# Rebalancing the recurrence's side work across scan steps: output-weight setup, bias addition, router logits and row scatters

A Trainium2 kernel in raw Bass, reviewed for correctness before it was run.

## The reference

~~~python
import numpy as np
import jax
import jax.numpy as jnp
def _softmax(x, axis=-1):
    return jax.nn.softmax(x, axis=axis)
def _gelu(x):
    return jax.nn.gelu(x, approximate=True)
def _silu(x):
    return jax.nn.silu(x)
def _sigmoid(x):
    return jax.nn.sigmoid(x)
def _layernorm(x, axis=-1, eps=1e-05):
    m = jnp.mean(x, axis=axis, keepdims=True)
    v = jnp.var(x, axis=axis, keepdims=True)
    return (x - m) / jnp.sqrt(v + eps)
def _scatter_add(tgt, idx, src, axis=0):
    return tgt.at[idx].add(src)
def _segment_sum(src, seg, n):
    return jax.ops.segment_sum(src, seg, n)
kernel_name = 'mk_perceiver_d1_seqx_r2_c810ee'
def setup_inputs(seed: int=0):
    np.random.seed(seed)
    _w = jnp.asarray
    def _rec_inputs():
        import jax
        import jax.numpy as jnp
        _rk = jax.random.key(seed)
        x = 7.22e-05 + 1 * jax.random.normal(jax.random.fold_in(_rk, 1), (32, 64, 512), jnp.float32)
        _lenS = 64 - jax.random.randint(jax.random.fold_in(_rk, 7), (32,), 0, max(1, 64 // 4) + 1, jnp.int32)
        _lenS2 = 1601 - jax.random.randint(jax.random.fold_in(_rk, 8), (32,), 0, max(1, 1601 // 4) + 1, jnp.int32)
        _ctx_1024P = jax.random.normal(jax.random.fold_in(_rk, 11), (32, 16, 512), jnp.float32)
        _ctx_1024c = jax.random.dirichlet(jax.random.fold_in(_rk, 511), 0.3 * jnp.ones((16,), jnp.float32), (32, 1601))
        _ctx_1024t = jnp.einsum('bsk,bkd->bsd', _ctx_1024c, _ctx_1024P)
        _ctx_1024t = _ctx_1024t * jax.lax.rsqrt(jnp.mean(jnp.square(_ctx_1024t)) + 1e-12) * 0.953939
        ctx_1024 = -0.000514642 + 1.00011 * (_ctx_1024t + 0.3 * jax.random.normal(jax.random.fold_in(_rk, 611), (32, 1601, 512), jnp.float32))
        return (x, ctx_1024)
    x, ctx_1024 = _rec_inputs()
    def _L0_xattn_setup():
        import jax, jax.numpy as jnp
        import numpy as np
        B, L_ENC, L_DEC, D = (16, 256, 128, 512)
        key = jax.random.key(seed)
        k1, k2, k3, k4, k5, k6 = jax.random.split(key, 6)
        encoder_hc = jax.random.normal(k1, (B, L_ENC, D), dtype=jnp.float32)
        decoder_hq = jax.random.normal(k2, (B, L_DEC, D), dtype=jnp.float32)
        w_sim = jax.random.normal(k3, (3 * D,), dtype=jnp.float32) * 0.02
        b_sim = jax.random.normal(k4, (1,), dtype=jnp.float32) * 0.02
        W_qv = jax.random.normal(k5, (4 * D, D), dtype=jnp.float32) * 0.02
        b_qv = jax.random.normal(k6, (D,), dtype=jnp.float32) * 0.02
        return {'encoder_hc': encoder_hc, 'decoder_hq': decoder_hq, 'w_sim': w_sim, 'b_sim': b_sim, 'W_qv': W_qv, 'b_qv': b_qv}
    _L0_xattn_all = _L0_xattn_setup()
    _L0_xattn_in = {k: v for k, v in _L0_xattn_all.items() if k in ('w_sim', 'b_sim', 'W_qv', 'b_qv')}
    del _L0_xattn_all
    def _L0_attn_setup():
        import jax, jax.numpy as jnp
        import numpy as np
        B, L, D = (8, 2048, 512)
        EPS = 1e-05
        key = jax.random.key(seed)
        ks = jax.random.split(key, 8)
        s = 0.02
        return {'x': jax.random.normal(ks[0], (B, L, D), dtype=jnp.float32), 'decay': jnp.full((D,), 0.9, dtype=jnp.float32), 'Wr': jax.random.normal(ks[1], (D, D), dtype=jnp.float32) * s, 'br': jnp.zeros((D,), dtype=jnp.float32), 'Wg': jax.random.normal(ks[2], (D, D), dtype=jnp.float32) * s, 'bg': jnp.zeros((D,), dtype=jnp.float32), 'Wo': jax.random.normal(ks[3], (D, D), dtype=jnp.float32) * s, 'bo': jnp.zeros((D,), dtype=jnp.float32), 'ln_w': jnp.ones((D,), dtype=jnp.float32), 'ln_b': jnp.zeros((D,), dtype=jnp.float32)}
    _L0_attn_all = _L0_attn_setup()
    _L0_attn_in = {k: v for k, v in _L0_attn_all.items() if k in ('decay', 'Wr', 'br', 'Wg', 'bg', 'Wo', 'bo', 'ln_w', 'ln_b')}
    del _L0_attn_all
    def _L0_ffn_setup():
        import jax, jax.numpy as jnp
        import numpy as np
        EPS = 1e-09
        key = jax.random.key(seed)
        k1, k2, k3, k4 = jax.random.split(key, 4)
        B, T, H, D, E = (2, 1024, 512, 512, 8)
        x = jax.random.normal(k1, (B, T, H), dtype=jnp.float32)
        gate_w = jax.random.normal(k2, (E, H), dtype=jnp.float32) * 0.02
        gate_up_proj = jax.random.normal(k3, (E, H, 2 * D), dtype=jnp.float32) * 0.02
        down_proj = jax.random.normal(k4, (E, D, H), dtype=jnp.float32) * 0.02
        return {'x': x, 'gate_w': gate_w, 'gate_up_proj': gate_up_proj, 'down_proj': down_proj}
    _L0_ffn_all = _L0_ffn_setup()
    _L0_ffn_in = {k: v for k, v in _L0_ffn_all.items() if k in ('gate_w', 'gate_up_proj', 'down_proj')}
    del _L0_ffn_all
    return {'x': x, 'ctx_1024': ctx_1024, 'L0_xattn_w_sim': _L0_xattn_in['w_sim'], 'L0_xattn_b_sim': _L0_xattn_in['b_sim'], 'L0_xattn_W_qv': _L0_xattn_in['W_qv'], 'L0_xattn_b_qv': _L0_xattn_in['b_qv'], 'L0_attn_decay': _L0_attn_in['decay'], 'L0_attn_Wr': _L0_attn_in['Wr'], 'L0_attn_br': _L0_attn_in['br'], 'L0_attn_Wg': _L0_attn_in['Wg'], 'L0_attn_bg': _L0_attn_in['bg'], 'L0_attn_Wo': _L0_attn_in['Wo'], 'L0_attn_bo': _L0_attn_in['bo'], 'L0_attn_ln_w': _L0_attn_in['ln_w'], 'L0_attn_ln_b': _L0_attn_in['ln_b'], 'L0_ffn_gate_w': _L0_ffn_in['gate_w'], 'L0_ffn_gate_up_proj': _L0_ffn_in['gate_up_proj'], 'L0_ffn_down_proj': _L0_ffn_in['down_proj']}
def reference(x, ctx_1024, L0_xattn_w_sim, L0_xattn_b_sim, L0_xattn_W_qv, L0_xattn_b_qv, L0_attn_decay, L0_attn_Wr, L0_attn_br, L0_attn_Wg, L0_attn_bg, L0_attn_Wo, L0_attn_bo, L0_attn_ln_w, L0_attn_ln_b, L0_ffn_gate_w, L0_ffn_gate_up_proj, L0_ffn_down_proj):
    import jax
    import jax.numpy as jnp
    def _L0_xattn_ref(encoder_hc, decoder_hq, w_sim, b_sim, W_qv, b_qv):
        import jax, jax.numpy as jnp
        import numpy as np
        B, L_ENC, L_DEC, D = (16, 256, 128, 512)
        d = encoder_hc.shape[-1]
        w1, w2, w3 = (w_sim[:d], w_sim[d:2 * d], w_sim[2 * d:])
        Sim = (encoder_hc @ w1)[:, :, None] + (decoder_hq @ w2)[:, None, :] + jnp.einsum('bid,bjd->bij', encoder_hc * w3, decoder_hq) + b_sim[0]
        A = jax.nn.softmax(Sim, axis=2)
        hq_hat = jnp.einsum('bij,bjd->bid', A, decoder_hq)
        Batt = jax.nn.softmax(jnp.max(Sim, axis=2), axis=1)
        hc_bar = jnp.einsum('bi,bid->bd', Batt, encoder_hc)[:, None, :]
        hc_hat = jnp.broadcast_to(hc_bar, encoder_hc.shape)
        feats = jnp.concatenate([encoder_hc, hq_hat, encoder_hc * hq_hat, encoder_hc * hc_hat], axis=-1)
        hcq = feats @ W_qv + b_qv
        return hcq
    def _L0_attn_ref(x, decay, Wr, br, Wg, bg, Wo, bo, ln_w, ln_b):
        import jax, jax.numpy as jnp
        import numpy as np
        B, L, D = (8, 2048, 512)
        EPS = 1e-05
        b, l, d = x.shape
        decay_factor = jax.nn.sigmoid(decay)
        one_minus = 1.0 - decay_factor
        z = jax.nn.sigmoid(jnp.einsum('bld,ed->ble', x, Wg) + bg)
        x_t_first = jnp.moveaxis(x, 1, 0)
        z_t_first = jnp.moveaxis(z, 1, 0)
        def step(h, inp):
            x_t, z_t = inp
            pred_x = h @ Wr.T + br
            error = x_t - pred_x
            h_new = decay_factor * h + one_minus * (z_t * error)
            return (h_new, h_new)
        h0 = jnp.zeros((b, d), dtype=x.dtype)
        _, ys = jax.lax.scan(step, h0, (x_t_first, z_t_first))
        y = jnp.moveaxis(ys, 0, 1)
        mean = jnp.mean(y, axis=-1, keepdims=True)
        var = jnp.mean(jnp.square(y - mean), axis=-1, keepdims=True)
        y = (y - mean) * jax.lax.rsqrt(var + EPS) * ln_w + ln_b
        return jnp.einsum('bld,ed->ble', y, Wo) + bo
    def _L0_ffn_ref(x, gate_w, gate_up_proj, down_proj):
        import jax, jax.numpy as jnp
        import numpy as np
        EPS = 1e-09
        B, T, H = x.shape
        E = gate_w.shape[0]
        top_k = 2
        hidden = x.reshape(-1, H)
        router_logits = hidden @ gate_w.T
        routing_weights = jax.nn.softmax(router_logits.astype(jnp.float32), axis=-1)
        topk_weights, topk_indices = jax.lax.top_k(routing_weights, top_k)
        topk_weights = topk_weights / (jnp.sum(topk_weights, axis=-1, keepdims=True) + EPS)
        N = hidden.shape[0]
        routed = jnp.zeros((N, E), dtype=router_logits.dtype)
        rows = jnp.arange(N)[:, None]
        routed = routed.at[rows, topk_indices].set(topk_weights.astype(router_logits.dtype))
        routed = routed / (jnp.sum(routed, axis=-1, keepdims=True) + EPS)
        routed = routed.astype(hidden.dtype)
        gate_up = jnp.einsum('th,ehq->teq', hidden, gate_up_proj)
        gate, up = jnp.split(gate_up, 2, axis=-1)
        expert_outputs = jnp.einsum('teq,eqh->teh', jax.nn.silu(gate) * up, down_proj)
        out = jnp.sum(expert_outputs * routed[:, :, None], axis=1)
        return out.reshape(B, T, H)
    x = x + _L0_xattn_ref(_layernorm(x, axis=-1), ctx_1024, L0_xattn_w_sim, L0_xattn_b_sim, L0_xattn_W_qv, L0_xattn_b_qv)
    x = x + _L0_attn_ref(_layernorm(x, axis=-1), L0_attn_decay, L0_attn_Wr, L0_attn_br, L0_attn_Wg, L0_attn_bg, L0_attn_Wo, L0_attn_bo, L0_attn_ln_w, L0_attn_ln_b)
    x = x + _L0_ffn_ref(_layernorm(x, axis=-1), L0_ffn_gate_w, L0_ffn_gate_up_proj, L0_ffn_down_proj)
    return x
_drawn_inputs = setup_inputs
def setup_inputs(seed=0):
    import zlib
    import numpy as np
    out = dict(_drawn_inputs(seed))
    spreads = {'L0_attn_decay': (0.8999999761581421, 0.2),
     'L0_attn_br': (0.0, 0.1),
     'L0_attn_bg': (0.0, 0.437),
     'L0_attn_bo': (0.0, 0.1),
     'L0_attn_ln_w': (1.0, 0.2),
     'L0_attn_ln_b': (0.0, 0.1)}
    factors = {}
    for name, (base, spread) in spreads.items():
        noise = np.random.default_rng([zlib.crc32(name.encode()), seed]).standard_normal(out[name].shape)
        drawn = base * np.exp(spread * noise) if base else spread * noise
        out[name] = jnp.asarray(drawn.astype(out[name].dtype))
    for name, factor in factors.items():
        out[name] = (out[name] * factor).astype(out[name].dtype)
    return out
~~~

## The kernel before

This version passed the check below.

Parts that the change does not touch are left out, as marked.

~~~python
from contextlib import ExitStack
import concourse.bass as bass
from concourse import mybir
F32 = mybir.dt.float32
F32R = mybir.dt.float32r
BF16 = mybir.dt.bfloat16
I32 = mybir.dt.int32
U32 = mybir.dt.uint32
ALU = mybir.AluOpType
ACT = mybir.ActivationFunctionType
AX = mybir.AxisListType
P = 128
LN_EPS = 1e-5
class Shapes:
    def __init__(self, x, ctx, gate_w):
        self.B, self.L, self.D = x.shape
        self.J = ctx.shape[1]
        self.E = gate_w.shape[0]
        self.N = self.B * self.L
        self.C = self.D // P
        self.PAIRS = self.N // P
        self.JT = -(-self.J // P)
# ... lines 23 to 27 left out
TWO = 6
TAIL_POS = 12
AV_ORDER = [*range(TWO, 13), *range(TWO)]
PARTS_ONE = [(6, 2, False), (8, 2, False), (10, 1, False), (11, 1, True)]
PART_ENDS = [1, 3, 4, 6]
AT_TILES = [(0, 4), (4, 3), (7, 3), (10, 3)]
AT_AFTER = [1, 3, 4, 4]
EXPS = 4
Q = 32
QUADS = P // Q
# ... lines 38 to 45 left out
FIRST_TURNS = turn_order(True, False)
FULL_TURNS = turn_order(True, True)
LAST_TURNS = turn_order(False, True)
def turn(bank, name, p, step):
    if step == "first":
        return FIRST_TURNS[bank].index(name)
    order = LAST_TURNS if step == "last" else FULL_TURNS
    return len(FIRST_TURNS[bank]) + p * len(FULL_TURNS[bank]) + order[bank].index(name)
def before(p):
    return p - 1, "first" if isinstance(p, int) and p == 0 else "full"
def later(p, n):
    return not isinstance(p, int) or p >= n
def cross_attention(nc, sh, ident, x, ctx, w_sim, b_sim, W_qv, b_qv, x1, x2, ahead):
    D, C, JT, JMAIN, JTAIL, PAIRS = sh.D, sh.C, sh.JT, sh.JMAIN, sh.JTAIL, sh.PAIRS
    ONE = JT - TWO
    DB = D // Q
    sems = []
    with ExitStack() as stack:
        def sb(name, shape, dt=F32):
            return stack.enter_context(nc.sbuf_tensor(name, shape, dt))
        def sem(name):
            sems.append(nc.alloc_semaphore(name=name))
# ... lines 68 to 111 left out
        S = stack.enter_context(nc.psum_tensor("S", [P, 4, 512], F32))
        T = [stack.enter_context(nc.psum_tensor(f"T{s}", [P, 512], F32)) for s in range(2)]
        O = stack.enter_context(nc.psum_tensor("O", [P, 512], F32))
        Y = stack.enter_context(nc.psum_tensor("Y", [P, 512], F32))
# ... lines 116 to 154 left out
        x1_ready = sem("x1_ready")
        def first(p):
            return isinstance(p, int) and p == 0
        def tile_rows(pos):
# ... lines 159 to 165 left out
        def bodies(eng, body):
            body(-1, 0, "first", 1)
            body(0, 0, "full", 2)
            with eng.Fori(0, (PAIRS - 4) // 2) as i:
# ... lines 170 to 243 left out
        def _(pool):
# ... lines 245 to 258 left out
            def own_weights(p, c):
                slot = c % 2
                if later(p, 1) or c >= 2:
                    pool.wait_ge(wb_used, C * p + c - 1)
                for b in range(2):
# ... lines 264 to 267 left out
            def body(p, s, step, loads):
                f = p + 1
                if step == "full":
                    pool.wait_ge(hcb_done, p + 1)
                    if first(p):
                        pool.wait_ge(wqv_in, 32)
                    own_weights(p, 0)
                    own_weights(p, 1)
                if step != "last":
                    if later(f, 2):
                        pool.wait_ge(x1_out, 16 * (f - 1))
                    pool.wait_ge(x_in, 16 * (f + 1))
                    pool.tensor_tensor(xb[1 - s if step != "first" else 0][:], x_sb[:], bqv_b[:], ALU.add).then_inc(xb_ready, 1)
                if step == "full":
                    own_weights(p, 2)
                    own_weights(p, 3)
                if loads is not None:
                    power(f + 1)
            pool.wait_ge(const_in, 176)
# ... lines 287 to 289 left out
        def _(pe):
# ... lines 291 to 319 left out
            def scores():
# ... lines 321 to 326 left out
                return last
            def product(lhsT, w, chunks, start):
                for c in chunks:
                    last = pe.matmul(Y[:], lhsT[:, c, :], w12[:, w + c, :], start=start and c == 0, stop=(w > 0 and c == C - 1))
                return last
            def own_product(p, s, chunks):
                for c in chunks:
                    pe.wait_ge(wb_ready, 2 * (C * p + c + 1))
                    for b in range(2):
# ... lines 336 to 362 left out
            def body(p, s, step, loads):
                front, back = step != "last", step != "first"
                f, fs = p + 1, (1 - s) if back else 0
                half = C // 2
                if back:
                    values(p, s, step)
# ... lines 369 to 371 left out
                    turn_tile(0, "hqh", tok_rows, p, step)
                    if first(p):
                        pe.wait_ge(w12_in, 16)
                    pe.wait_ge(hcb_step, p + 1)
                    pe.wait_ge(hqT_ready, p + 1)
                    product(hqT, 0, range(C), True)
                    own_product(p, s, range(half))
                else:
                    pe.wait_ge(spread_ready, QUADS)
# ... lines 381 to 386 left out
                if back:
                    pe.wait_ge(t_free[0], turn(0, "hqh", p, step) + 1)
                    product(f3, C, range(half), False)
                    own_product(p, s, range(half, C))
                if front:
                    turn_probs(0, p, step)
                    turn_probs(1, p, step)
                if back:
                    product(f3, C, range(half, C), False).then_inc(y_done, 1)
                if front:
                    turn_probs(2, p, step)
                    turn_probs(3, p, step)
                if loads is not None:
                    turn_tokens(f + 1)
            bodies(pe, body)
# ... lines 402 to 412 left out
        def _(act):
# ... lines 414 to 428 left out
            def body(p, s, step, loads):
                front, back = step != "last", step != "first"
                f, fs = p + 1, (1 - s) if back else 0
                if back:
# ... lines 433 to 451 left out
                if front:
                    queries(f, 2)
                    queries(f, 3)
                if loads is not None:
                    act.wait_ge(s1_ready, f + 1)
                    norm(f + 1)
                if front:
# ... lines 459 to 473 left out
                    drain_probs(act, copy, 3, p, step)
                if loads is not None:
                    tokens(f + 1, s if back else 1)
            for e in range(QUADS):
# ... lines 478 to 484 left out
        def _(dve):
# ... lines 486 to 502 left out
            def turn_ahead(f, fs, loads, turns):
                if loads is not None:
                    dve.wait_ge(ctx_two_in[fs], 32 * loads)
                    if later(f, 1):
# ... lines 507 to 527 left out
            def body(p, s, step, loads):
                front, back = step != "last", step != "first"
                f, fs = p + 1, (1 - s) if back else 0
                if front:
# ... lines 532 to 579 left out
                if back and front:
                    second_factor(p, s, step)
                if loads is not None:
                    norm_stats(f + 1)
                if front:
                    row_max(f)
                    dve.wait_ge(s1_ready, f + 1)
                    dve.tensor_scalar(tcol[:], mx[:], s1[:, 0:1], bsim_b[:, 0:1], ALU.add, ALU.add).then_inc(tcol_ready, 1)
                    if loads is not None:
                        turn_ahead(f + 1, s if back else 1, loads, (0,))
                    drain_probs(dve, copy, 0, p, step)
# ... lines 591 to 594 left out
                    dve.reciprocal(rz[:], zsum[:]).then_inc(rz_ready, 1)
                    if loads is not None:
                        turn_ahead(f + 1, s if back else 1, None, (1, 2))
                if back:
# ... lines 599 to 609 left out
def make_identity(nc, ident):
    with nc.semaphore("ident_zero") as ident_zero, nc.Block() as block:
# ... lines 612 to 617 left out
class RecurrenceWeights:
    def __init__(self, nc, sh, Wr, Wo, decay, ln_w, ln_b, bo, gate_w, stack):
        def sb(name, shape):
            return stack.enter_context(nc.sbuf_tensor(name, shape, F32))
# ... lines 622 to 632 left out
        self.loaded = stack.enter_context(nc.semaphore("recurrence_w_in"))
        self.u, self.c = ([sb(f"g_{n}{s}", [P, sh.D]) for s in range(2)] for n in "uc")
        self.uc_out = [stack.enter_context(nc.semaphore(f"uc_out{s}")) for s in range(2)]
# ... lines 636 to 643 left out
class GatesAhead:
    def __init__(self, nc, sh, x1, Wg, x2, stack):
        self.tiles = 8
        self.wg_rows = x2[:, self.tiles:self.tiles + sh.C, :]
        self.x_in, self.w_in = (stack.enter_context(nc.semaphore(n)) for n in ("gates_x_in", "gates_w_in"))
# ... lines 649 to 653 left out
def recurrence_gates(nc, sh, ident, x1, bg, br, decay, u_d, c_d, rw, rt, ahead):
    D, C, N = sh.D, sh.C, sh.N
    TILES = N // P
    with ExitStack() as stack:
        def sb(name, shape, dt=F32):
            return stack.enter_context(nc.sbuf_tensor(name, shape, dt))
        def sem(name):
            return stack.enter_context(nc.semaphore(name))
# ... lines 662 to 679 left out
        T = [stack.enter_context(nc.psum_tensor(f"g_T{s}", [P, 512], F32)) for s in range(2)]
        Z = [stack.enter_context(nc.psum_tensor(f"g_Z{s}", [P, 512], F32)) for s in range(2)]
        WT = T + Z
        row_in = sem("g_row_in")
        x_mid, x_end = sem("g_x_mid"), sem("g_x_end")
        MID, END = ahead.tiles, ahead.tiles + C
# ... lines 686 to 725 left out
        def _(pool):
# ... lines 727 to 747 left out
            def step(k, m, stored):
                if not (isinstance(k, int) and k + 2 >= TILES):
                    power(k + 2, m % 2)
                if not (isinstance(k, int) and k + 1 >= TILES):
                    less_br(k + 1, (m + 1) % 4)
                if later(k, 2):
# ... lines 754 to 809 left out
        def _(act):
# ... lines 811 to 831 left out
            def step(k, s):
                if not (isinstance(k, int) and k + 1 >= TILES):
                    drain(k + 1, 1 - s)
                if later(k, 1):
                    gate(k - 1, 1 - s)
                if not (isinstance(k, int) and k + 2 >= TILES):
                    norm(k + 2, s)
            norm(0, 0)
# ... lines 840 to 855 left out
        def _(dve):
# ... lines 857 to 904 left out
            def step(k, s, stored):
                if later(k, 2):
                    u_product(k - 2, s, stored)
                if isinstance(k, int) and k == TILES - 1:
                    permute_wr(0)
                if not (isinstance(k, int) and k + 1 >= TILES):
                    low_x(k + 1, 1 - s)
                if not (isinstance(k, int) and k + 3 >= TILES):
                    statistics(k + 3, 1 - s)
                gate(k, s)
# ... lines 915 to 932 left out
class Routing:
    def __init__(self, nc, sh, x2, stack):
# ... lines 935 to 939 left out
        def sb(name, shape, dt=F32):
            return stack.enter_context(nc.sbuf_tensor(name, shape, dt))
# ... lines 942 to 950 left out
        self.x_rows = nc.dram_tensor("routed_x", (self.rows, sh.D), F32, kind="Internal").ap()
        self.y_rows = nc.dram_tensor("routed_y", (self.tiles * P, sh.D), F32, kind="Internal").ap()
def recurrence(nc, sh, ident, x1, u_d, c_d, rw, rt, ex):
    D, C, E, B = sh.D, sh.C, sh.E, sh.B
    TILES, ST = sh.N // P, P // B
    TOP_OPS = 7
    PLACE_OPS = 4
    LAG, RING = 5, 4
    with ExitStack() as stack:
        def sb(name, shape, dt=F32):
            return stack.enter_context(nc.sbuf_tensor(name, shape, dt))
        def sem(name):
            return stack.enter_context(nc.semaphore(name))
        def psum(name):
            return stack.enter_context(nc.psum_tensor(name, [P, 512], F32))
# ... lines 966 to 977 left out
        mhalf = sb("r_mhalf", [P, 1])
        ut = [sb(f"ut{s}", [P, ST, P]) for s in range(2)]
        ct = [sb(f"ct{s}", [P, ST, P]) for s in range(2)]
        H = sb("H", [P, P])
        m = sb("m", [P, P])
        gd = sb("gd", [P, P])
        g = sb("g", [P, P])
        yT = [sb(f"yT{s}", [P, C, ST, B]) for s in range(2)]
        WoT = sb("WoT", [P, C, D])
        xn3 = [sb(f"xn3{s}", [P, D]) for s in range(RING - 2)] + rw.u
# ... lines 988 to 1025 left out
        consts, df_ready = sem("r_consts"), sem("df_ready")
        w_permuted, router_full, gwT_ready = sem("w_permuted"), sem("router_full"), sem("gwT_ready")
        bo_step, bo_full, bo_ready = sem("bo_step"), sem("bo_full"), sem("bo_ready")
        wo_step, wo_full, wo_ready = sem("wo_step"), sem("wo_full"), sem("wo_ready")
        pred_full, m_done, gd_done, g_ready = sem("pred_full"), sem("m_done"), sem("gd_done"), sem("g_ready")
        h_ready, yT_ready = sem("h_ready"), sem("yT_ready")
        y_full, st2_done, ln2_ready, rs2_ready = sem("y_full"), sem("st2_done"), sem("ln2_ready"), sem("rs2_ready")
        wo_done, xp_ready, x2_ready = sem("wo_done"), sem("xp_ready"), sem("x2_ready")
        st3_done, ln3_ready, rs3_ready = sem("st3_done"), sem("ln3_ready"), sem("rs3_ready")
        xn3_ready, xn3_full, xn3T_ready = sem("xn3_ready"), sem("xn3_full"), sem("xn3T_ready")
        lg_done, nmx_ready, ex_ready = sem("lg_done"), sem("r_nmx_ready"), sem("ex_ready")
        top_step, pfx_done, place_step, places_ready = sem("top_step"), sem("pfx_done"), sem("place_step"), sem("places_ready")
        plan_consts, iotas, cnt_full, plan_step = sem("plan_consts"), sem("iotas"), sem("cnt_full"), sem("plan_step")
        x_scattered = [sem(f"x_scattered{s}") for s in range(2)]
        block = stack.enter_context(nc.Block())
        x1_tiles = x1.rearrange("k p d -> (k p) d").rearrange("(b k t) d -> k t b d", t=ST, k=TILES)
        def first(k):
            return isinstance(k, int) and k == 0
        def k1(k):
            return isinstance(k, int) and k == 1
        def has(j):
            return not isinstance(j, int) or 0 <= j < TILES
        def walk(eng, body):
            for k in range(TILES):
# ... lines 1050 to 1057 left out
        def _(sp):
            def load_uc(k, s):
                steps = bass.ds(k * ST, ST) if isinstance(k, int) else bass.ds(sp.snap(k * ST), ST)
                sp.dma_start(ut[s][:], u_d[:, steps, :]).then_inc(uc_in[s], 16)
                sp.dma_start(ct[s][:], c_d[:, steps, :]).then_inc(uc_in[s], 16)
# ... lines 1063 to 1069 left out
            AHEAD = TILES - 2
# ... lines 1071 to 1081 left out
            def body(k, s, more):
# ... lines 1083 to 1087 left out
                if more:
                    sp.wait_ge(h_ready, ST * k + ST)
                    load_uc(nxt, s)
            assert ex.SLOTS * ex.PARTS < AHEAD
# ... lines 1092 to 1098 left out
        def _(pool):
# ... lines 1100 to 1131 left out
            def power3(j):
# ... lines 1133 to 1137 left out
                pool.tensor_tensor(nr3[:], nm3[:], rs3[:], ALU.mult).then_inc(rs3_ready, 1)
            def add_bo(j, s, half, loads):
                cols = slice(half * D // 2, (half + 1) * D // 2)
                if half == 0:
                    pool.wait_ge(x_in[s], 16 * loads)
                if first(j):
                    pool.wait_ge(bo_ready, 1)
                pool.tensor_tensor(xt[s][:, cols], xt[s][:, cols], bo_b[:, cols], ALU.add).then_inc(xp_ready, 1)
            def body(k, n, scan, loads):
                s = n % 2
                bo_loads = (k + 1) // 2 if isinstance(k, int) else loads - 1 + s
                if not scan:
                    if has(k - 1):
                        power2(k - 1, 1 - s)
                        for half in range(2):
                            add_bo(k - 1, 1 - s, half, bo_loads)
                    if has(k - 2):
                        power3(k - 2)
                    pool.wait_ge(places_ready, k - 4)
                    for which in range(2):
                        scatter(k - 5, (n - 5) % RING, which)
                    return
                for st in range(ST):
                    if not (st == 0 and first(k)):
                        t = ST * k + st
                        pool.wait_ge(h_ready, t)
                        if st == 0:
                            pool.wait_ge(uc_in[s], 32 * loads)
                        if st == 1 and has(k - 5):
                            pool.wait_ge(places_ready, k - 4)
                        pool.tensor_tensor(gd[:], H[:], df_h[:], ALU.mult).then_inc(gd_done, 1)
                        pool.wait_ge(gd_done, t)
                        pool.tensor_tensor(g[:], gd[:], ct[s][:, st, :], ALU.add).then_inc(g_ready, 1)
                    if st == 2 and has(k - 1):
                        power2(k - 1, 1 - s)
                    if st == 3 and has(k - 2):
                        power3(k - 2)
                    if st in (1, 2) and has(k - 5):
                        scatter(k - 5, (n - 5) % RING, st - 1)
                    if st in (0, 3) and has(k - 1):
                        add_bo(k - 1, 1 - s, st // 3, bo_loads)
            walk(pool, body)
            for s in range(2):
                pool.wait_ge(x_scattered[s], 16 * TILES)
        @block.tensor
        def _(pe):
            def turn_weight(n):
                pe.wait_ge(w_permuted, n + 1)
                if n >= 2:
                    pe.wait_ge(wo_ready, n - 1)
                for c in range(C):
                    last = pe.transpose((Yb, XT)[n % 2][:, c * P:(c + 1) * P], w_perm[n % 2][:, c, :], ident[:])
                last.then_inc(wo_full, 1)
            def bo_product(c):
                pe.wait_ge(bo_step, c + 1)
                pe.matmul(Bo[:, c * P:(c + 1) * P], bo_col[:, c:c + 1].to_broadcast([P, P]), ident[:],
                          start=True, stop=True).then_inc(bo_full, 1)
            def turn_router():
                pe.wait_ge(rw.loaded, rw.all_loaded)
                for c in range(C):
                    last = pe.transpose(Lg[:, c * E:(c + 1) * E], gw[:, c * P:(c + 1) * P], ident[0:E, 0:E])
                last.then_inc(router_full, 1)
            def predict(k, s, st):
                pe.wait_ge(yT_ready, ST * k + st)
                src, prev = (yT[s], st - 1) if st else (yT[1 - s], ST - 1)
                for c in range(C):
                    for o in range(C):
                        last = pe.matmul(Pb[o * B:(o + 1) * B, 0:P], src[:, c, prev, :], WrT[:, c, o * P:(o + 1) * P],
                                         start=(c == 0), stop=(c == C - 1))
                last.then_inc(pred_full, 1)
            def logits(j):
                pe.wait_ge(xn3T_ready, j + 1)
                if first(j):
                    pe.wait_ge(gwT_ready, 1)
                if has(j - 1):
                    pe.wait_ge(ex_ready, j)
                for c in range(C):
                    last = pe.matmul(Lg[:, 0:B], xn3T[:, c, :], gwT[:, c, None, :].to_broadcast([P, B // E, E]),
                                     start=(c == 0), stop=(c == C - 1))
                last.then_inc(lg_done, 1)
            def wo_chunk(j, s, c):
                if c == 0:
                    if has(j - 2):
                        pe.wait_ge(x2_ready, j - 1)
                    if first(j):
                        pe.wait_ge(wo_ready, C)
                last = pe.matmul(Wb[s][:], yT[s][:, c].rearrange("p t b -> p (t b)"), WoT[:, c, :], start=(c == 0), stop=(c == C - 1))
                if c == C - 1:
                    last.then_inc(wo_done, 1)
            def turn_y(j, s):
                if has(j - 1):
                    pe.wait_ge(st2_done, j)
                for c in range(C):
                    last = pe.transpose(Yb[:, c * P:(c + 1) * P], yT[s][:, c].rearrange("p t b -> p (t b)"), ident[:])
                last.then_inc(y_full, 1)
            def turn_xn3(j, n):
                pe.wait_ge(xn3_ready, j + 1)
                if has(j - 1):
                    pe.wait_ge(xn3T_ready, j)
                for c in range(C):
                    last = pe.transpose(XT[:, c * P:(c + 1) * P], xn3[n][:, c * P:(c + 1) * P], ident[:])
                last.then_inc(xn3_full, 1)
            def prefix(j):
                pe.wait_ge(top_step, TOP_OPS * (j + 1))
                if has(j - 1):
                    pe.wait_ge(places_ready, j)
                pe.matmul(Rk[:, 0:P], tri[:], oh[:, None, :].to_broadcast([P, P // E, E]), start=True, stop=False)
                pe.matmul(Rk[:, 0:P], ones[:], rt.acc[:, None, :].to_broadcast([P, P // E, E]),
                          start=False, stop=True).then_inc(pfx_done, 1)
            def body(k, n, scan, loads):
                s = n % 2
                for st in range(ST):
                    if scan and not (st == 0 and first(k)):
                        predict(k, s, st)
                    if first(k) and st >= 2:
                        turn_weight(st)
                        bo_product(st)
                    if k1(k) and st == 0:
                        turn_router()
                    if has(k - 1):
                        if st == 0 and not scan:
                            pe.wait_ge(yT_ready, ST * k)
                        wo_chunk(k - 1, 1 - s, st)
                        if st == 0:
                            turn_y(k - 1, 1 - s)
                    if st == 1 and has(k - 3):
                        turn_xn3(k - 3, (n - 3) % RING)
                    if st == 2 and has(k - 3):
                        logits(k - 3)
                    if st == 3 and has(k - 4):
                        prefix(k - 4)
            for c in range(2):
                turn_weight(c)
                bo_product(c)
            walk(pe, body)
            pe.wait_ge(places_ready, TILES)
            pe.matmul(Rk[:, 0:P], ones[:], rt.acc[:, None, :].to_broadcast([P, P // E, E]), start=True, stop=True).then_inc(cnt_full, 1)
        @block.scalar
        def _(act):
            act.wait_ge(rw.loaded, rw.all_loaded)
            act.activation(df_h[:], dec_h[:], ACT.Sigmoid).then_inc(df_ready, 1)
            def take_wo(k):
                act.wait_ge(wo_full, k + 1)
                act.copy(WoT[:, :, k * P:(k + 1) * P],
                         (Yb, XT)[k % 2][:].rearrange("p (c e) -> p c e", c=C)).then_inc(wo_ready, 1)
            def take_router():
                act.wait_ge(router_full, 1)
                act.copy(gwT[:], Lg[:, 0:C * E].rearrange("p (c e) -> p c e", c=C)).then_inc(gwT_ready, 1)
            def take_xn3(j):
                act.wait_ge(xn3_full, j + 1)
                if has(j - 1):
                    act.wait_ge(lg_done, j)
                act.copy(xn3T[:], XT[:].rearrange("p (c i) -> p c i", c=C)).then_inc(xn3T_ready, 1)
            def exp(j):
                tile = rt.ew[:, idx(act, j), :]
                act.wait_ge(nmx_ready, j + 1)
                act.activation(tile, Lg[:, 0:E], ACT.Exp, bias=nmx[:, 0:1]).then_inc(ex_ready, 1)
            def norm3(k, n, loads):
                tile = rt.x2[:, idx(act, k - 2), :]
                act.wait_ge(rs3_ready, 2 * (k - 1))
                if has(k - 6):
                    act.wait_ge(x_scattered[n % 2], scattered(k, loads))
                act.activation(xn3[(n - 2) % RING][:], tile, ACT.Identity, scale=rs3[:, 0:1], bias=nr3[:, 0:1]).then_inc(xn3_ready, 1)
            def body(k, n, scan, loads):
                if first(k):
                    for c in range(2, C):
                        take_wo(c)
                if k1(k):
                    take_router()
                if has(k - 3):
                    take_xn3(k - 3)
                if scan and has(k - 3):
                    exp(k - 3)
                if has(k - 2):
                    norm3(k, n, loads)
                if not scan and has(k - 3):
                    exp(k - 3)
            for c in range(2):
# ... lines 1316 to 1320 left out
        def _(dve):
# ... lines 1322 to 1324 left out
            def scale_wo(k):
# ... lines 1326 to 1334 left out
                dve.tensor_scalar(dst, src, w_nmean[:, k:k + 1], None, ALU.add).then_inc(w_permuted, 1)
            def add_lnb():
                dve.wait_ge(bo_full, C)
                dve.tensor_tensor(bo_b[:], bo_b[:], Bo[:], ALU.add).then_inc(bo_ready, 1)
# ... lines 1339 to 1344 left out
            def norm_stats(src, st, mv, ve, nm, done, ready, j):
# ... lines 1346 to 1349 left out
                dve.tensor_scalar(ve[:], mv[:, 1:2], LN_EPS, None, ALU.add).then_inc(ready, 1)
                if nm is not None:
                    dve.tensor_scalar(nm[:], mv[:, 0:1], -1.0, None, ALU.mult).then_inc(ready, 1)
            def stats2(j):
# ... lines 1354 to 1370 left out
            def top_logit(j):
                dve.wait_ge(lg_done, j + 1)
                if has(j - 1):
                    dve.wait_ge(ex_ready, j)
                dve.tensor_reduce(nmx[:], Lg[:, 0:E], axis=AX.X, op=ALU.max, negate=True).then_inc(nmx_ready, 1)
            def compare_experts(j):
                n = TOP_OPS * j
                ew = rt.ew[:, idx(dve, j), :]
                other, this = ew[:, None, :].to_broadcast([P, E, E]), ew[:, :, None].to_broadcast([P, E, E])
                dve.wait_ge(ex_ready, j + 1)
                if later(j, 1):
                    dve.wait_ge(places_ready, j)
# ... lines 1383 to 1402 left out
                dve.tensor_tensor(row[:], Rk[:, 0:E], ebase[:], ALU.add).then_inc(place_step, 1)
                dve.tensor_tensor(rt.acc[:], rt.acc[:], oh[:], ALU.add).then_inc(place_step, 1)
                dve.wait_ge(place_step, ops + 1)
                dve.tensor_tensor(row2[:], oh2[:], row[:, None, :].to_broadcast([P, 2, E]), ALU.mult).then_inc(place_step, 1)
                dve.wait_ge(place_step, ops + 3)
                dve.tensor_reduce(plf[:], row2[:], axis=AX.X, op=ALU.add).then_inc(place_step, 1)
                dve.tensor_reduce(pl, row2[:], axis=AX.X, op=ALU.add)
                dve.wait_ge(place_step, ops + 4)
                if has(k - 6):
                    dve.wait_ge(x_scattered[n % 2], scattered(k, loads))
                dve.tensor_copy(pl_i[n % 2][:], plf[:]).then_inc(places_ready, 1)
            def scan_step(k, s, st, loads):
                t = ST * k + st
                if st == 0:
                    dve.wait_ge(uc_in[s], 32 * loads)
                if st == 0 and first(k):
                    dve.tensor_copy(H[:], ct[s][:, st, :]).then_inc(h_ready, 1)
                else:
                    dve.wait_ge(pred_full, t)
                    dve.tensor_tensor(m[:], Pb[:, 0:P], ut[s][:, st, :], ALU.mult).then_inc(m_done, 1)
                    dve.wait_ge(m_done, t)
                    dve.wait_ge(g_ready, t)
                    dve.tensor_tensor(H[:], g[:], m[:], ALU.subtract).then_inc(h_ready, 1)
                dve.wait_ge(h_ready, t + 1)
                dve.transpose(yT[s][:, :, st, :], H[:]).then_inc(yT_ready, 1)
            def body(k, n, scan, loads):
                s = n % 2
                if scan:
                    scan_step(k, s, 0, loads)
                if first(k):
                    dve.wait_ge(w_permuted, 2)
                    scale_bo(2)
                if k1(k):
                    add_lnb()
                if has(k - 2):
                    residual(k - 2, s)
                if scan and has(k - 4):
                    compare_experts(k - 4)
                if scan:
                    scan_step(k, s, 1, loads)
                if first(k):
                    scale_wo(2)
                if has(k - 1):
                    stats2(k - 1)
                if scan and has(k - 4):
                    rank_experts(k - 4)
                if scan:
                    scan_step(k, s, 2, loads)
                if first(k):
                    dve.wait_ge(w_permuted, 3)
                    scale_bo(3)
                if has(k - 2):
                    stats3(k - 2)
                if not scan and has(k - 4):
                    compare_experts(k - 4)
                    rank_experts(k - 4)
                if scan:
                    scan_step(k, s, 3, loads)
                if first(k):
                    scale_wo(3)
                if has(k - 3):
                    top_logit(k - 3)
                if has(k - 4):
                    row_places(k, n, loads)
            walk(dve, body)
            n = 0
            def then(*ops):
                nonlocal n
                for op in ops:
                    op.then_inc(plan_step, 1)
                n += len(ops)
                dve.wait_ge(plan_step, n)
            dve.wait_ge(iotas, 2)
            dve.wait_ge(plan_consts, 1 + 2 * E)
            dve.wait_ge(cnt_full, 1)
# ... lines 1478 to 1504 left out
class Experts:
    SLOTS, PARTS = 3, 3
    def __init__(self, nc, sh, gate_up, down, stack):
        F = down.shape[1]
# ... lines 1509 to 1511 left out
        self.low = stack.enter_context(nc.sbuf_tensor("w_low", [P, self.SLOTS, self.PARTS, sh.C, F], F32R))
        self.w_in = [stack.enter_context(nc.semaphore(f"expert_w_in{s}")) for s in range(self.SLOTS)]
        self.w_next = [stack.enter_context(nc.semaphore(f"expert_w_next{s}")) for s in range(self.PARTS)]
# ... lines 1515 to 1518 left out
def experts(nc, sh, ident, ex, rt, out):
    D, C, E, F, SLOTS, PARTS = sh.D, sh.C, sh.E, ex.F, ex.SLOTS, ex.PARTS
    TOKEN_TILES, ST = sh.N // P, P // sh.B
    POOLS, FIRSTS, LEAD = 4, 9, 3
    EPS = 1e-9
    GATE, UP, DOWN = range(PARTS)
    TILES = rt.tiles
    assert TILES % 2 == 1
    with ExitStack() as stack:
        def sb(name, shape, dt=F32):
            return stack.enter_context(nc.sbuf_tensor(name, shape, dt))
        def sem(name):
            return stack.enter_context(nc.semaphore(name))
        def psum(name):
            return stack.enter_context(nc.psum_tensor(name, [P, 512], F32))
# ... lines 1534 to 1563 left out
        block = stack.enter_context(nc.Block())
        out_tiles = out.rearrange("b (k t) d -> k t b d", t=ST)
        def store_rows(eng, half):
            mine = range(POOLS + half, TOKEN_TILES, 2)
            for k in mine:
                eng.wait_ge(dve_added, k - POOLS + 1)
                for t in range(ST):
                    eng.dma_start(out[:, k * ST + t, :], rt.x2[t * sh.B:(t + 1) * sh.B, k, :]).then_inc(dve_out[half], 16)
            eng.wait_ge(dve_out[half], 16 * ST * len(mine))
        def entry(eng, tab, t, lo, hi):
            return eng.value_load(tab[0:1, bass.ds(t if isinstance(t, int) else eng.snap(t), 1)], min_val=lo, max_val=hi)
# ... lines 1575 to 1660 left out
        def _(pe):
# ... lines 1662 to 1689 left out
            def body(t, s, n):
# ... lines 1691 to 1697 left out
                if later(t, 1):
                    turn_h(t - 1)
                if not later(t, 1):
                    turn_x(t + 1, 1 - s, n)
                pe.wait_ge(w_parts, pe.snap(parts + UP + 1))
                product(U, xH[s], xL[s], slot, UP).then_inc(u_full, 1)
                if later(t, 1) and n is not None:
                    turn_x(t + 1, 1 - s, n)
                if later(t, 1):
# ... lines 1707 to 1752 left out
        def _(dve):
# ... lines 1754 to 1866 left out
            dve.wait_ge(dve_in, 16 * (TOKEN_TILES - FIRSTS) + 16 * (TOKEN_TILES - POOLS))
            def first(k):
                x2 = rt.x2[:, k, :]
                dve.scalar_tensor_tensor(x2, y[k], weight[0][:, k:k + 1], x2, ALU.mult, ALU.add).then_inc(first_added, 1)
# ... lines 1871 to 1877 left out
            for k in range(POOLS, TOKEN_TILES):
                if FIRSTS <= k + 1 < TOKEN_TILES:
                    first(k + 1)
                second(k)
def program(nc, x, ctx, w_sim, b_sim, W_qv, b_qv, decay, Wr, br, Wg, bg, Wo, bo, ln_w, ln_b, gate_w, gate_up, down, out):
    sh = Shapes(x, ctx, gate_w)
    C = sh.C
    x1 = nc.dram_tensor("x1", (sh.PAIRS, P, sh.D), F32, kind="Internal").ap()
    u_d = nc.dram_tensor("u", (C * sh.B, sh.L, P), F32, kind="Internal").ap()
    c_d = nc.dram_tensor("c", (C * sh.B, sh.L, P), F32, kind="Internal").ap()
    with ExitStack() as stack:
        ident = stack.enter_context(nc.sbuf_tensor("ident", [P, P], F32))
        make_identity(nc, ident)
        x2 = stack.enter_context(nc.sbuf_tensor("x2", [P, sh.N // P, sh.D], F32))
# ... lines 1892 to 1901 left out
_INS = ["x", "ctx_1024", "L0_xattn_w_sim", "L0_xattn_b_sim", "L0_xattn_W_qv", "L0_xattn_b_qv",
        "L0_attn_decay", "L0_attn_Wr", "L0_attn_br", "L0_attn_Wg", "L0_attn_bg", "L0_attn_Wo", "L0_attn_bo",
        "L0_attn_ln_w", "L0_attn_ln_b", "L0_ffn_gate_w", "L0_ffn_gate_up_proj", "L0_ffn_down_proj"]
def kernel(**inputs):
# ... lines 1906 to 1910 left out
    for name in _INS:
        a = _np.ascontiguousarray(inputs[name])
        arrays[f"in_{name}_dram"] = a
        args.append(nc.dram_tensor(f"in_{name}_dram", a.shape, mybir.dt.from_np(a.dtype), kind="ExternalInput").ap())
    out = nc.dram_tensor("out_0_dram", inputs["x"].shape, F32, kind="ExternalOutput").ap()
# ... lines 1916 to 1919 left out
~~~

## The change

The recurrence is a serial chain of scan steps, and each engine fits its side work between the links of that chain. This version spreads that work more evenly. The last output-weight transpose moves from tile 0 into tile 1, the first output product starts one step later, and the logits matmuls are split over two steps. The bias addition moves to the early steps, and each scatter is issued only once the step's prediction is done, so that it falls where the scan's vector work is not waiting on it.

~~~diff
--- before.py
+++ after.py
@@ -1167,16 +1167,18 @@
                             pool.wait_ge(places_ready, k - 4)
                         pool.tensor_tensor(gd[:], H[:], df_h[:], ALU.mult).then_inc(gd_done, 1)
                         pool.wait_ge(gd_done, t)
                         pool.tensor_tensor(g[:], gd[:], ct[s][:, st, :], ALU.add).then_inc(g_ready, 1)
+                    half = st - 2 if k == 1 else st
+                    if 0 <= half < 2 and has(k - 1):
+                        add_bo(k - 1, 1 - s, half, bo_loads)
                     if st == 2 and has(k - 1):
                         power2(k - 1, 1 - s)
                     if st == 3 and has(k - 2):
                         power3(k - 2)
                     if st in (1, 2) and has(k - 5):
+                        pool.wait_ge(pred_full, ST * k + st)
                         scatter(k - 5, (n - 5) % RING, st - 1)
-                    if st in (0, 3) and has(k - 1):
-                        add_bo(k - 1, 1 - s, st // 3, bo_loads)
             walk(pool, body)
             for s in range(2):
                 pool.wait_ge(x_scattered[s], 16 * TILES)
         @block.tensor
@@ -1204,18 +1206,20 @@
                     for o in range(C):
                         last = pe.matmul(Pb[o * B:(o + 1) * B, 0:P], src[:, c, prev, :], WrT[:, c, o * P:(o + 1) * P],
                                          start=(c == 0), stop=(c == C - 1))
                 last.then_inc(pred_full, 1)
-            def logits(j):
-                pe.wait_ge(xn3T_ready, j + 1)
-                if first(j):
-                    pe.wait_ge(gwT_ready, 1)
-                if has(j - 1):
-                    pe.wait_ge(ex_ready, j)
-                for c in range(C):
+            def logits(j, chunks):
+                if 0 in chunks:
+                    pe.wait_ge(xn3T_ready, j + 1)
+                    if first(j):
+                        pe.wait_ge(gwT_ready, 1)
+                    if has(j - 1):
+                        pe.wait_ge(ex_ready, j)
+                for c in chunks:
                     last = pe.matmul(Lg[:, 0:B], xn3T[:, c, :], gwT[:, c, None, :].to_broadcast([P, B // E, E]),
                                      start=(c == 0), stop=(c == C - 1))
-                last.then_inc(lg_done, 1)
+                if C - 1 in chunks:
+                    last.then_inc(lg_done, 1)
             def wo_chunk(j, s, c):
                 if c == 0:
                     if has(j - 2):
                         pe.wait_ge(x2_ready, j - 1)
@@ -1248,23 +1252,26 @@
                 s = n % 2
                 for st in range(ST):
                     if scan and not (st == 0 and first(k)):
                         predict(k, s, st)
-                    if first(k) and st >= 2:
-                        turn_weight(st)
-                        bo_product(st)
-                    if k1(k) and st == 0:
+                    if first(k) and st == 2 or k1(k) and st == 0:
+                        turn_weight(2 if first(k) else 3)
+                        bo_product(2 if first(k) else 3)
+                    if k1(k) and st == 1:
                         turn_router()
                     if has(k - 1):
                         if st == 0 and not scan:
                             pe.wait_ge(yT_ready, ST * k)
-                        wo_chunk(k - 1, 1 - s, st)
+                        for c in ((), (0,), (1,), (2, 3))[st] if k1(k) else (st,):
+                            wo_chunk(k - 1, 1 - s, c)
                         if st == 0:
                             turn_y(k - 1, 1 - s)
                     if st == 1 and has(k - 3):
                         turn_xn3(k - 3, (n - 3) % RING)
-                    if st == 2 and has(k - 3):
-                        logits(k - 3)
+                    if has(k - 3) and scan and st >= 2:
+                        logits(k - 3, (2 * st - 4, 2 * st - 3))
+                    if has(k - 3) and not scan and st == 2:
+                        logits(k - 3, range(C))
                     if st == 3 and has(k - 4):
                         prefix(k - 4)
             for c in range(2):
                 turn_weight(c)
@@ -1431,18 +1438,18 @@
                     scan_step(k, s, 0, loads)
                 if first(k):
                     dve.wait_ge(w_permuted, 2)
                     scale_bo(2)
-                if k1(k):
-                    add_lnb()
                 if has(k - 2):
                     residual(k - 2, s)
                 if scan and has(k - 4):
                     compare_experts(k - 4)
                 if scan:
                     scan_step(k, s, 1, loads)
                 if first(k):
                     scale_wo(2)
+                if k1(k):
+                    add_lnb()
                 if has(k - 1):
                     stats2(k - 1)
                 if scan and has(k - 4):
                     rank_experts(k - 4)
~~~

## The check

The check is the build for the chip, then a run in the instruction-level simulator with its race detector on. The run must end, and the outputs must be finite and agree with the reference within bounds. The ways it can end:

A. it passes
B. a data race: two accesses to the same memory (SBUF, PSUM or DRAM) that nothing orders, a PSUM bank conflict among them
C. a semaphore race: a wait that different increments can meet, or an increment or clear that is not ordered with a wait and can change what the wait sees
D. deadlock or hang: instructions wait on each other for ever, whether the build finds the cycle, the simulator stops, or the run times out
E. NaN or inf turns up in an output or on the way
F. wrong values: finite, but they differ from the reference by more than the check allows
G. a read of memory that was never written or still holds another tile's data, or an access out of bounds
H. the build refuses the kernel: no space, an operand or instruction that the hardware rules do not allow, or a check of the builder such as low-precision accumulation
I. the chip stops the program with an error

## The review, before the run

Constants: B=32, so ST=4, TILES=16, C=4, E=8. The change touches PE, Pool and DVE in `recurrence`; ACT and SP are unchanged.

**Bank Yb around tile 1 (least trusted).** `turn_weight(n)` writes `(Yb, XT)[n % 2]`, and ACT empties the bank in `take_wo(n)`, which increments `wo_ready`. `turn_weight(2)` fills Yb at k=0, st=2, and `take_wo(2)` raises `wo_ready` to 3. The next writer of Yb is `turn_y(0)`, at k=1, st=0.

`turn_y` has no guard of its own for j=0, because its only wait sits under `if has(j - 1)`. Before the change, `wo_chunk(0, 0, 0)` ran just ahead of it at st=0 and executed `pe.wait_ge(wo_ready, C)`, which covered `take_wo(2)`.

Now the chunk list for k=1 is `((), (0,), (1,), (2, 3))[st]`. Nothing runs at st=0, and the `wo_ready >= 4` wait moves to st=1, after `turn_y(0)`.

The other PE waits before `turn_y(0)` are these:
- `predict(1, 1, 0)` waits `yT_ready >= 4`, from the DVE scan.
- `turn_weight(3)` waits `w_permuted >= 4`, from DVE, and `wo_ready >= n - 1 = 2`. That proves only `take_wo(0)` and `take_wo(1)`.
- `bo_product(3)` waits `bo_step >= 4`, from DVE.

The visible DVE and Pool work up to that point takes nothing from ACT later than `df_ready`. The elided `scale_wo(3)` reuses `w_perm[1]`, so it needs only the turn of weight 1.

No edge therefore leads from ACT's read of Yb in `take_wo(2)` to PE's overwrite in `turn_y(0)`. ACT will normally have finished about two scan steps earlier, so values would probably be right, but only timing ensures it. The PSUM page of the Trainium skill also makes a matmul write overlapping an ACT read of one bank and quadrant a collision.

**XT.** `turn_weight(3)` waits `wo_ready >= 2`, so `take_wo(1)` is done. The next writer, `turn_xn3(0)` at k=3, follows the `wo_ready >= 4` wait. Safe.

**WoT and wo_done.** Chunk 0 at k=1, st=1 waits for all four copies. Chunks 0 to 3 each run once, and `wo_done` rises once, at c=3. `yT[0]` is rewritten at k=2 only after `pred_full >= 8`, which PE issues after those chunks. Safe.

**Bo and bo_b.** `bo_product(3)` makes `bo_full` 4 at PE k=1, st=0. `add_lnb` now follows scan step 1, whose prediction PE issues after that. Pool's first `add_bo` moves to st=2, after the g product that DVE's step 2 needs. No cycle.

**add_bo.** For k=1, `half` is 0, 1 at st=2, 3; otherwise at st=0, 1. Two `xp_ready` increments per tile remain, in Pool order. `residual(k - 2)` needs the previous trip's pair. `k == 1` is a plain comparison; a symbolic k would still give both halves if it evaluates to a boolean.

**Scatter wait.** `predict(k, st)` brings `pred_full` to exactly 4k+st. It needs DVE step st-1, whose g Pool has already issued. PE's waits in between rest on work from trip k-1 or earlier DVE steps. No deadlock.

**Logits.** `(2 * st - 4, 2 * st - 3)` gives (0,1) at st=2 and (2,3) at st=3. Start is at c=0, stop and `lg_done` at c=3. The matmuls in between use Pb and Wb, so the open group in Lg survives. `top_logit` waits `lg_done`; `take_xn3` waits it before overwriting `xn3T`. The non-scan tail runs all four chunks at st=2.

**Router.** `turn_router` at k=1, st=1 writes Lg long before `logits(0)`, which waits `gwT_ready`. Safe.

**Shapes, dtypes, numerics.** Unchanged; the accumulation order is the same.

Only the Yb reuse stays open, and it is an unordered read and write, not a wrong count.

Chances: A 0.17, B 0.74, C 0.02, D 0.03, E 0.005, F 0.015, G 0.005, H 0.01, I 0.005.

Forecast: B.

## The result

The version failed with a data race.

~~~text
PsumBankConflict: PSUM bank conflict (core 0): PE WRITE(Yb) and the earlier Activation READ(Yb) both use PSUM bank 1, partitions 0-31, and nothing orders them: the earlier instruction is Activation instruction #529 and engine PE is only synchronized with Activation instructions through #528. Two engines may not access one 2048-byte PSUM bank within the same 32-partition quadrant at the same time, reads included and whether or not their bytes overlap (here partitions 0-127 on Activation and 0-127 on PE): the bank is one single-ported RAM per partition and the hardware does not arbitrate. On trn2 the NEFF runs to completion and NRT reports TRAINIUM_NC_ERROR_TYPE_PSUM_COLLISION (NRT_EXEC_COMPLETED_WITH_ERR, code 1004), a colliding read can return corrupted data and a colliding Activation or DVE write is mostly dropped; measured for every pairing of a PE write, an Activation read or write and a DVE read or write in one block, clean across quadrants and across banks. Order the two with a semaphore wait, or put them on different banks. (neuron-cc's scheduler fences such pairs, in a pass concourse does not run; Tile serializes the accesses to each PSUM bank.)
Prior Instruction I-6151 : ACT TensorCopy wait:S[wo_full]>=3 out=[dt.float32@WoT_set+256:[[2048, 128], [512, 4], [1, 128]]] in=[dt.float32@Yb_set:[[512, 128], [1, 512]]]  update:S[wo_ready]++1
Current Instruction I-4718 :  PE Matmult out=[dt.float32@Yb_set:[[512, 128], [1, 128]]] in=[dt.float32@ident_set:[[128, 128], [1, 128]], dt.float32@yT0_set:[[512, 128], [1, 128]]] start_tensor_calc=True stop_tensor_calc=True is_transpose=True tile_size=(128, 128) tile_position=(0, 0) 
~~~

## The repair

A later version passed the same check. Against the failing version:

~~~diff
--- before.py
+++ after.py
@@ -1223,18 +1223,20 @@
                 if c == 0:
                     if has(j - 2):
                         pe.wait_ge(x2_ready, j - 1)
                     if first(j):
                         pe.wait_ge(wo_ready, C)
                 last = pe.matmul(Wb[s][:], yT[s][:, c].rearrange("p t b -> p (t b)"), WoT[:, c, :], start=(c == 0), stop=(c == C - 1))
                 if c == C - 1:
                     last.then_inc(wo_done, 1)
             def turn_y(j, s):
+                if first(j):
+                    pe.wait_ge(wo_ready, C - 1)
                 if has(j - 1):
                     pe.wait_ge(st2_done, j)
                 for c in range(C):
                     last = pe.transpose(Yb[:, c * P:(c + 1) * P], yT[s][:, c].rearrange("p t b -> p (t b)"), ident[:])
                 last.then_inc(y_full, 1)
             def turn_xn3(j, n):
                 pe.wait_ge(xn3_ready, j + 1)
                 if has(j - 1):
                     pe.wait_ge(xn3T_ready, j)
~~~

## Why

**The fault.** Bank Yb has two users early in the recurrence. `turn_weight(n)` writes `(Yb, XT)[n % 2]`, so `turn_weight(2)` fills Yb at k=0, st=2. ACT's `take_wo(2)` reads it out and raises `wo_ready` to 3. The next PE writer of Yb is `turn_y(0, 0)` at k=1, st=0.

`turn_y` had no guard for its first use: `if has(j - 1):` is false at j=0. The kernel before was ordered by a neighbour. At st=0 it called `wo_chunk(0, 0, 0)` first, and that executed `pe.wait_ge(wo_ready, C)`, with C=4, for WoT. The same wait also covered `take_wo(2)`'s read of Yb.

The changed line `for c in ((), (0,), (1,), (2, 3))[st] if k1(k) else (st,):` gives no chunk at st=0. The wait moves to st=1, behind `turn_y(0, 0)`. The last PE wait on `wo_ready` ahead of it is then in `turn_weight(3)`: n - 1 = 2, which proves `take_wo(0)` and `take_wo(1)` only. That call writes XT, so 2 is correct for its own purpose.

The message fits. The ACT instruction waits `S[wo_full]>=3` and writes `WoT_set+256`, which is 2 × 128, so it is `take_wo(2)`. The PE instruction is a transpose from `yT0_set` into `Yb_set`. PE is synchronised "only" through Activation #528 and the reader is #529. That #528 is `take_wo(1)` fits the count of 2, but is not printed. Both accesses span partitions 0-127 and their bytes overlap, so this is a write over data that may not have been read yet, as well as a bank conflict.

**The repair.** `if first(j): pe.wait_ge(wo_ready, C - 1)` in `turn_y` waits for 3. ACT raises the count in order, so 3 means `take_wo(2)` has completed, and PE issues the transposes after the wait. This is a real edge and cures the fault.

It cannot block for ever: `take_wo(2)` needs `wo_full >= 3`, which PE raised in tile 0. Waiting for C would also order the two, but would include `take_wo(3)`, which reads XT (not run). Later trips keep their `st2_done` wait.

The moved `add_bo`, the scatter's `pred_full` wait, the split `logits` and the moved `add_lnb` have no part in the fault. The repair leaves them as they were and the later version passed.

**Not settled.** The run does not show whether the two instructions overlapped in time, or what values the failing version would have produced.

## On a chip

It can do harm on a chip if the two accesses overlap in time: the Trainium skill's "PSUM — Partial Sum Buffer" page reports that a PE write meeting a ScalarE read in one bank and quadrant raises `PSUM_COLLISION` (status 1004) and mostly corrupts the read, here a block of the output weights. The code lets the read start about two scan steps before the write, so an actual overlap may be rare, but nothing shown measures it.

## The review in hindsight

The review was right, in letter, bank and instruction pair. The deciding step was to ask what had guarded `turn_y(0)` before: "`turn_y` has no guard of its own for j=0, because its only wait sits under `if has(j - 1)`", followed by the finding that `pe.wait_ge(wo_ready, C)` had moved behind it to st=1.

It then listed the PE waits of k=1, st=0 in front of the write and worked out that `turn_weight(3)` reaches only `wo_ready >= 2`, one short of `take_wo(2)`. The tool's #528 against #529 agrees with that.

Its claim that no path through DVE or Pool supplies the edge rested partly on lines left out, and the review limited itself to "visible" work there, apart from one inference about the left-out `scale_wo(3)`; the tool's message closes that gap. Its remark that values "would probably be right" is a guess about timing that no run above tests. The places it cleared (scatter wait, logits split, `add_bo`, XT) are supported by the repaired version passing with them unchanged.

## What to carry to other kernels

When work that carries a semaphore wait is moved later, list everything behind its old place on the same engine and check which of it relied on that wait, above all first-trip code whose own guard is skipped by a condition such as `has(j - 1)`. For a PSUM bank shared by setup and steady-state work, name the last reader before the first steady-state write and find the exact count that proves it finished. A wait one count lower can be right for another bank and still leave this one open.
